# A change to a kernel

A Trainium2 kernel in raw Bass. Each change is traced through the code before it is run; then its result is given, and at the end why.

## The inputs

From the reference program:

~~~python
kernel_name = 'mk_seq_preln_d2_jaxref_r8_3d6d4e'
~~~

The reference program's inputs, by name, type and shape:

~~~text
L0_attn_x: float32 [1, 2048, 128]
L0_attn_w_qkv: float32 [384, 128]
L0_attn_w_proj: float32 [128, 128]
L0_attn_q_norm_w: float32 [8]
L0_attn_k_norm_w: float32 [8]
L0_ffn_w_freq_real: float32 [128, 128]
L0_ffn_w_freq_imag: float32 [128, 128]
L0_ffn_bias: float32 [128]
L1_attn_Wq: float32 [128, 128]
L1_attn_bq: float32 [128]
L1_attn_Wk: float32 [128, 128]
L1_attn_bk: float32 [128]
L1_attn_Wv: float32 [128, 128]
L1_attn_bv: float32 [128]
L1_attn_Wo: float32 [128, 128]
L1_attn_bo: float32 [128]
L1_attn_stdp: float32 [16]
L1_ffn_Wq: float32 [128, 2560]
L1_ffn_Wkv: float32 [128, 5120]
L1_ffn_Ws: float32 [128, 40]
L1_ffn_Wd: float32 [128, 40]
L1_ffn_Wo: float32 [64, 640]
~~~

## The kernel

This version passes the check below. Parts that the changes do not touch are left out, as marked.

~~~python
from contextlib import ExitStack
import numpy as np
import concourse.bass as bass
from concourse import mybir
F32 = mybir.dt.float32
F32R = mybir.dt.float32r
BF16 = mybir.dt.bfloat16
ALU = mybir.AluOpType
ACT = mybir.ActivationFunctionType
AX = mybir.AxisListType
P = 128
T = 2048
NT = T // P
D = 128
CH = 512
NC = T // CH
TPC = CH // P
H0, D0 = 16, 8
GH = 4
NG = H0 // GH
H1, E1, D1 = 8, 5, 64
TOP = 3
LN_EPS = 1e-5
RMS_EPS = 1e-6
NEG = -1e30
NP0, NP1 = 6, 5
NS = 2
NR = 2
LOW = -3e38
M1 = NT // 2
U1 = NC * M1
ACC = 6
# ... lines 33 to 67 left out
        start, step = u - U1 + PROJ1[0], (PROJ1[1] - PROJ1[0]) / NT
# ... lines 69 to 89 left out
def paced(preparation, units):
    places = {("q2", 0, c): MAX0[c] for c in range(NC)}
    places |= {("q2", g, NC - 1): units * g + MAX0[-1] for g in range(1, NG)}
    at, knots, costs = 0.0, [(0.0, -30.0)], []
    for step, cost in preparation:
        if step in places:
            knots.append((at, places[step]))
        costs.append(at)
        at += cost
    return [(float(np.interp(a, *zip(*knots))), step) for a, (step, _) in zip(costs, preparation)]
def merge(preparation, units, foreground):
    seq, i = [], 0
    for u in range(2 * units):
        while i < len(preparation) and preparation[i][0] < u / 2:
            seq.append(preparation[i][1])
            i += 1
        seq += foreground(u // 2, u % 2)
    assert i == len(preparation)
    return seq
class Ring:
    def __init__(self, banks, seq, by_dve, by_act):
        self.banks = banks
        self.turn, self.read, self.by_act, self.order = {}, {}, by_act, []
        counts = {True: 0, False: 0}
        for step in seq:
            if step[0] in by_dve + by_act:
                a = step[0] in by_act
                counts[a] += 1
                self.turn[step], self.read[step] = len(self.order), counts[a]
                self.order.append(step)
    def bank(self, step):
        return self.banks[self.turn[step] % len(self.banks)]
def build(nc, A):
    ctx = ExitStack()
    with ctx:
        def sem(name):
            return ctx.enter_context(nc.semaphore(name))
        def sbuf(stack, name, shape, dt=F32):
            return stack.enter_context(nc.sbuf_tensor(name, shape, dt))
        ps = ctx.enter_context(nc.psum_tensor("ps", [P, 8, CH], F32))
        x = sbuf(ctx, "x", [P, NT, D])
        ident = sbuf(ctx, "ident", [P, P])
# ... lines 132 to 137 left out
        oT = sbuf(ctx, "oT", [P, 2, CH])
        fold = sbuf(ctx, "fold", [P, D1])
        ones = sbuf(ctx, "ones", [P, 1])
        wout = sbuf(ctx, "wout", [P, 3, D])
        small = ExitStack()
        sm = lambda name, shape, dt=F32: sbuf(small, name, shape, dt)
        wgate = sm("wgate", [P, 2, H1 * E1])
        wlin = sm("wlin", [P, 4, D])
        blin = sm("blin", [P, 3, D])
        bqcol = sm("bqcol", [P, 1])
        stdp = sm("stdp", [P, 3, H0])
        blockm = sm("blockm", [P, D])
        bd = sm("bd", [P, 2, D])
        bsum = sm("bsum", [P, H0])
        lden = sm("lden", [P, 2, TPC, H0])
        small.close()
        relu = sbuf(ctx, "relu", [P, NR, CH])
        kd = sbuf(ctx, "kd", [P, NC // 2, CH], F32R)
        sq2 = sbuf(ctx, "sq2", [P, TPC, D1 + 1])
        l0 = ExitStack()
        s0 = lambda name, shape, dt=F32: sbuf(l0, name, shape, dt)
        identb = s0("identb", [P, P], BF16)
        masksb = s0("masksb", [P, 2, P], BF16)
        wqkv = s0("wqkv", [P, 3 * D])
        wproj = s0("wproj", [P, D])
        normw = s0("normw", [P, 2, D0])
        rope = s0("rope", [P, NT, 2, D0 // 2])
        mix = s0("mix", [P, P])
        bias0 = s0("bias0", [P, D])
        ms = s0("ms", [P, NT, 2 * H0])
        mxp = s0("mxp", [P, TPC, GH, NC])
        mx = s0("mx", [P, TPC, GH])
        rden = s0("rden", [P, TPC, GH])
        stageq = s0("stageq", [P, NT, GH, 32])
        stagek = s0("stagek", [P, NT, GH, 32])
        stagev = s0("stagev", [P, 2, NT, GH, 32])
        qT = s0("qT", [P, 2, T], F32R)
        early = ExitStack()
        se = lambda name, shape, dt=F32: sbuf(early, name, shape, dt)
        masks = se("masks", [P, 2, P])
        dft = se("dft", [P, 2, P])
        ndft = se("ndft", [P, P])
        wfreq = se("wfreq", [P, 2, P])
        ab = se("ab", [P, 2, P])
        early.close()
        pbuf0 = s0("pbuf0", [P, NP0, 2, CH])
        xn = s0("xn", [P, NT, D])
        xnT = s0("xnT", [P, T])
        linear = ExitStack()
        lt = sbuf(linear, "lt", [P, 2, 2, CH])
        aT = sbuf(linear, "aT", [P, T])
        a_n = sbuf(linear, "a_n", [P, NT, D])
        linear.close()
        qkv = s0("qkv", [P, NT, 3 * D])
        linear = ExitStack()
# ... lines 193 to 201 left out
        kM = (kM0, kM1)
# ... lines 203 to 242 left out
        s_load = sem("s_load")
# ... lines 244 to 258 left out
        s_ms = sem("s_ms")
        s_rms = sem("s_rms")
        s_roped = sem("s_roped")
        s_stagek = sem("s_stagek")
        s_stageq = sem("s_stageq")
        s_stagev = sem("s_stagev")
        s_turn0 = sem("s_turn0")
        s_read0d = sem("s_read0d")
        s_read0a = sem("s_read0a")
        s_turn1 = sem("s_turn1")
        s_read1d = sem("s_read1d")
        s_read1a = sem("s_read1a")
        s_m = sem("s_m")
        s_sc = sem("s_sc")
        s_exp = sem("s_exp")
        s_av = sem("s_av")
        s_oT = sem("s_oT")
        s_pj = sem("s_pj")
        s_res = sem("s_res")
        s_mixw = sem("s_mixw")
        s_mixc = sem("s_mixc")
        s_gaddv = sem("s_gaddv")
        s_xl = sem("s_xl")
        s_sig = sem("s_sig")
        s_rank = sem("s_rank")
        s_lin = sem("s_lin")
        s_lind = sem("s_lind")
        s_lina = sem("s_lina")
        s_lden = sem("s_lden")
        s_at = sem("s_at")
        s_aT = sem("s_aT")
# ... lines 290 to 294 left out
        s_gadd = sem("s_gadd")
        s_hi1 = sem("s_hi1")
        s_st1 = sem("s_st1")
        s_kd = sem("s_kd")
        s_m1 = sem("s_m1")
        s_sc1 = sem("s_sc1")
        s_exp1 = sem("s_exp1")
        s_av1 = sem("s_av1")
        s_den1 = sem("s_den1")
        s_den1s = sem("s_den1s")
        s_oT1 = sem("s_oT1")
        s_z = sem("s_z")
        STEPS0 = [(c, jt) for c in range(NC) for jt in range(TPC * (c + 1))]
        N0 = len(STEPS0)
        LAST0 = [TPC * (c + 1) * (c + 2) // 2 for c in range(NC)]
        def foreground0(u, half):
            if half == 0:
                return [("S", u)] if u < 2 * N0 * NG else []
            seq = []
            k = (u - 3) // 2
            if u % 4 == 1 and 0 <= k < N0 * NG:
                seq += [("V", k - 1), ("V", k)]
                if k % N0 + 1 in LAST0:
                    seq.append(("O", k // N0, LAST0.index(k % N0 + 1)))
            k = u // 2 - 4
            if u % 2 and 0 <= k < N0 * NG and k % N0 + 1 in LAST0:
                seq.append(("F", k // N0, LAST0.index(k % N0 + 1)))
            return seq
        def foreground1(u, half):
            seq = [("S", 2 * u + half)] if u < U1 * H1 else []
            if half == 0:
# ... lines 326 to 351 left out
        NORM = {step: i for i, step in enumerate(
# ... lines 353 to 356 left out
        ring0 = Ring(RING0, SEQ0, ("max", "F", "pj", "mix", "lin"), ("k", "q", "q2", "at", "lt", "lt2"))
# ... lines 358 to 361 left out
        def wait_read(eng, ring, step):
            a, d = (s_read0a, s_read0d) if ring is ring0 else (s_read1a, s_read1d)
            eng.wait_ge(a if step[0] in ring.by_act else d, ring.read[step])
        def wait_turn(eng, ring, step):
            eng.wait_ge(s_turn0 if ring is ring0 else s_turn1, ring.turn[step] + 1)
        def diag(c, jt):
            return max(0, P * (jt - TPC * c))
        def wait_experts(eng, m):
            if m < NT and m % 2:
                eng.wait_ge(s_gaddv, (m + 1) // 2)
            else:
                eng.wait_ge(s_gadd, m // 2 + 1 if m < NT else m - NT // 2 + 1)
        PAIRS = {r: slice((r - 1) * (2 * E1 - r) // 2, r * (2 * E1 - r - 1) // 2) for r in range(1, E1)}
        def ranks(eng, order_after, a):
# ... lines 376 to 387 left out
        first, rest = slice(0, GH), slice(GH, H0)
        def heads(i, hs):
            n = hs.stop - hs.start
            hh = slice(H0 * i + hs.start, H0 * i + hs.stop)
            a = qkv[:, :, 0:2 * D].rearrange("p n (h d) -> p n h d", d=D0)[:, :, hh, :]
            w = normw[:, i, :].unsqueeze(1).unsqueeze(1).to_broadcast([P, NT, n, D0])
            cos, sin = (rope[:, :, r, :].unsqueeze(2).to_broadcast([P, NT, n, D0 // 2]) for r in range(2))
            return a, ms[:, :, hh], tmp[:, :, hh, :], w, cos, sin
        def norm_and_rotate(eng, order_after, hs):
            half = D0 // 2
            parts = [heads(i, hs) for i in range(2)]
            for a, m, t, w, cos, sin in parts:
                ins = eng.tensor_tensor(a, a, m.unsqueeze(3).to_broadcast(list(a.shape)), ALU.mult)
            order_after(ins)
            for a, m, t, w, cos, sin in parts:
                ins = eng.tensor_tensor(a, a, w, ALU.mult)
            order_after(ins)
            for a, m, t, w, cos, sin in parts:
                eng.tensor_tensor(t[:, :, :, 0:half], a[:, :, :, 0:half], sin, ALU.mult)
                ins = eng.tensor_tensor(t[:, :, :, half:D0], a[:, :, :, half:D0], sin, ALU.mult)
            order_after(ins)
            for a, m, t, w, cos, sin in parts:
                eng.tensor_tensor(a[:, :, :, 0:half], a[:, :, :, 0:half], cos, ALU.mult)
                ins = eng.tensor_tensor(a[:, :, :, half:D0], a[:, :, :, half:D0], cos, ALU.mult)
            order_after(ins)
            for a, m, t, w, cos, sin in parts:
                eng.tensor_tensor(a[:, :, :, 0:half], a[:, :, :, 0:half], t[:, :, :, half:D0], ALU.subtract)
                ins = eng.tensor_tensor(a[:, :, :, half:D0], a[:, :, :, half:D0], t[:, :, :, 0:half], ALU.add)
            return ins
        block = ctx.enter_context(nc.Block())
        @block.sync
        def _(sp):
            sp.dma_start(x[:], A["x"].rearrange("(n p) d -> p n d", p=P)).then_inc(s_load, 16)
            sp.dma_start(ident[:], A["ident"]).then_inc(s_load, 16)
            sp.dma_start(wqkv[:], A["wqkvT"]).then_inc(s_load, 16)
            sp.dma_start(normw[:, 0, :], A["qnw"].partition_broadcast(P)).then_inc(s_load, 16)
            sp.dma_start(normw[:, 1, :], A["knw"].partition_broadcast(P)).then_inc(s_load, 16)
            sp.dma_start(rope[:], A["rope"].rearrange("(n p) a f -> p n a f", p=P)).then_inc(s_load, 16)
            sp.dma_start(masks[:], A["masks"].rearrange("a p q -> p a q")).then_inc(s_load, 16)
            sp.dma_start(wproj[:], A["wprojT"]).then_inc(s_load, 16)
            sp.dma_start(dft[:], A["dft"].rearrange("a p q -> p a q")).then_inc(s_load, 16)
            sp.dma_start(wfreq[:, 0, :], A["wre"]).then_inc(s_load, 16)
            sp.dma_start(wfreq[:, 1, :], A["wim"]).then_inc(s_load, 16)
            sp.dma_start(bias0[:], A["bias0"].partition_broadcast(P)).then_inc(s_load, 16)
            for i, name in enumerate(["lWq", "lWk", "lWv", "lWo"]):
                sp.dma_start(wlin[:, i, :], A[name]).then_inc(s_load1, 16)
            for i, name in enumerate(["lbk", "lbv", "lbo"]):
                sp.dma_start(blin[:, i, :], A[name].partition_broadcast(P)).then_inc(s_load1, 16)
            sp.dma_start(bqcol[:], A["lbq"].rearrange("(p a) -> p a", a=1)).then_inc(s_load1, 16)
            sp.dma_start(stdp[:, 0, :], A["stdp"].partition_broadcast(P)).then_inc(s_load1, 16)
            sp.dma_start(blockm[:], A["blockm"]).then_inc(s_load1, 16)
            sp.dma_start(wgate[:, 0, :], A["Ws"]).then_inc(s_load1, 16)
            sp.dma_start(wgate[:, 1, :], A["Wd"]).then_inc(s_load1, 16)
            for i in range(3):
                r = min(P, E1 * D1 - P * i)
                sp.dma_start(wout[0:r, i, :], A["Wo"][P * i:P * i + r, :]).then_inc(s_load1, 16)
            sp.dma_start(fold[:], A["fold"]).then_inc(s_load1, 16)
            sp.wait_ge(s_res, NC)
            for h in range(H1):
                if h:
                    sp.wait_ge(s_wh, 3 * h)
                c0 = h * E1 * D1
                sp.dma_start(wraw[:, 0, :], A["Wq"][:, c0:c0 + E1 * D1]).then_inc(s_w, 16)
                for i in range(2):
                    c1 = i * H1 * E1 * D1 + c0
                    sp.dma_start(wraw[:, 1 + i, :], A["Wkv"][:, c1:c1 + E1 * D1]).then_inc(s_w, 16)
            out_v = A["out"].rearrange("(n p) d -> p n d", p=P)
            for c in range(NC):
                wait_read(sp, ring1, ("y", TPC * (c + 1) - 1))
                sp.dma_start(out_v[:, TPC * c:TPC * (c + 1), :], x[:, TPC * c:TPC * (c + 1), :]).then_inc(s_out, 16)
            sp.wait_ge(s_out, 16 * NC)
        @block.tensor
        def _(pe):
            def transpose_tiles(src, ready, count):
                for c in range(NC):
                    pe.wait_ge(ready, count(c))
                    for i in range(TPC):
                        n = TPC * c + i
                        mm = pe.transpose(ps[:, c, P * i:P * (i + 1)], src[:, n, :], ident[:])
                    mm.then_inc(s_tp, 1)
            pe.wait_ge(s_load, 16 * 12)
            transpose_tiles(xn, s_xn, lambda c: c + 1)
            for n in range(NT):
# ... lines 471 to 473 left out
                pe.matmul(ps[:, 4 + n % 4, 0:3 * D], xnT[:, P * n:P * (n + 1)], wqkv[:],
                          start=True, stop=True).then_inc(s_qkv, 1)
            pe.wait_ge(s_qkvev, NT)
            pe.wait_ge(s_const, 1)
            pe.matmul(ps[:, 0, 0:P], wfreq[:, 0, :], dft[:, 0, :], start=True, stop=False)
            pe.matmul(ps[:, 0, 0:P], wfreq[:, 1, :], dft[:, 1, :], start=False, stop=True)
            pe.matmul(ps[:, 1, 0:P], wfreq[:, 1, :], dft[:, 0, :], start=True, stop=False)
            pe.matmul(ps[:, 1, 0:P], wfreq[:, 0, :], ndft[:], start=False, stop=True).then_inc(s_mixw, 1)
            pe.wait_ge(s_mixc, 1)
            pe.matmul(ps[:, 2, 0:P], ab[:, 0, :], dft[:, 0, :], start=True, stop=False)
            pe.matmul(ps[:, 2, 0:P], ab[:, 1, :], ndft[:], start=False, stop=True).then_inc(s_mixw, 1)
            pe.wait_ge(s_mixc, 2)
            def take(ring, step):
                turn = ring.turn[step]
                if turn >= len(ring.banks):
                    wait_read(pe, ring, ring.order[turn - len(ring.banks)])
                return ring.bank(step)
            def chunk_transposes(ring, step, src, rows=P):
                b = take(ring, step)
                for i in range(TPC):
                    mm = pe.transpose(ps[0:rows, b, P * i:P * (i + 1)], src(i), ident[:])
                return mm
            for step in SEQ0:
# ... lines 497 to 500 left out
                    chunk_transposes(ring0, step, lambda i: stagek[:, TPC * c + i, :, :].rearrange(
                        "p h r -> p (h r)")).then_inc(s_turn0, 1)
                elif kind in ("q", "q2"):
                    _, g, c = step
                    pe.wait_ge(s_stageq, g + 1)
                    if kind == "q2":
                        pe.wait_ge(s_m, NC * g + c + 1)
                    chunk_transposes(ring0, step, lambda i: stageq[:, TPC * c + i, :, :].rearrange(
                        "p h r -> p (h r)")).then_inc(s_turn0, 1)
                elif kind == "max":
                    _, g, c, i, b, h, n = step
                    bank = take(ring0, step)
                    wait_read(pe, ring0, ("q", g, c))
                    wait_read(pe, ring0, ("k", g, b))
                    w = P * (i + 1) if b == c else CH
                    for a in range(n):
                        it = TPC * c + i
                        mm = pe.matmul(ps[:, bank, w * a:w * (a + 1)], qT[:, g % 2, P * it:P * (it + 1)],
                                       kM[g % 2][:, h + a, CH * b:CH * b + w], start=True, stop=b < c)
                        if b == c:
                            mm = pe.matmul(ps[:, bank, w * (a + 1) - P:w * (a + 1)], identb[:], masksb[:, 0, :],
                                           start=False, stop=True)
                    mm.then_inc(s_turn0, 1)
                elif kind == "S":
                    u = step[1]
                    g, (c, jt) = u // (2 * N0), STEPS0[u // 2 % N0]
                    off = diag(c, jt)
                    if u >= NS:
                        pe.wait_ge(s_exp, u - NS + 1)
                    wait_read(pe, ring0, ("q2", g, c))
                    wait_read(pe, ring0, ("k", g, c))
                    for i in range(2):
                        h = 2 * (u % 2) + i
                        b = 2 * (u % NS) + i
                        mm = pe.matmul(ps[:, b, off:CH], kM[g % 2][:, h, P * jt:P * (jt + 1)],
                                       qT[:, g % 2, CH * c + off:CH * (c + 1)], start=True, stop=jt < TPC * c)
                        if jt >= TPC * c:
                            mm = pe.matmul(ps[:, b, off:off + P], identb[:], masksb[:, 1, :], start=False, stop=True)
                    mm.then_inc(s_sc, 1)
                elif kind == "V":
                    k = step[1]
                    g, (c, jt) = k // N0, STEPS0[k % N0]
                    off = diag(c, jt)
                    pe.wait_ge(s_stagev, g + 1)
                    pe.wait_ge(s_exp, 2 * k + 2)
                    if jt == 0 and g * NC + c:
                        pe.wait_ge(s_oT, g * NC + c)
                    for h in range(GH):
                        u = 2 * k + h // 2
                        mm = pe.matmul(ps[32 * h:32 * h + 32, ACC, off:CH], stagev[:, g % 2, jt, h, :],
                                       pbuf0[:, u % NP0, h % 2, off:CH], start=jt == 0, stop=jt == TPC * (c + 1) - 1,
                                       tile_position=(0, 32 * h))
                    mm.then_inc(s_av, 1)
                elif kind == "F":
                    _, g, c = step
                    m = g * NC + c
                    pe.wait_ge(s_oT, m + 1)
                    chunk_transposes(ring0, step,
                                     lambda i: oT[:, m % 2, P * i:P * (i + 1)]).then_inc(s_turn0, 1)
                elif kind in ("at", "lt", "lt2"):
                    c = step[1]
                    if kind == "at":
                        wait_read(pe, ring0, ("F", NG - 1, c))
                    else:
                        pe.wait_ge(s_xn, NC + NORM["sd" if kind == "lt" else "sd2", c] + 1)
                    chunk_transposes(ring0, step, lambda i: xn[:, TPC * c + i, :]).then_inc(s_turn0, 1)
                elif kind == "lin":
# ... lines 568 to 580 left out
                elif kind in ("pj", "mix"):
                    c = step[1]
                    b = take(ring0, step)
                    wait_read(pe, ring0, ("at" if kind == "pj" else "lt", c))
                    for i in range(TPC):
                        n = TPC * c + i
# ... lines 587 to 595 left out
            def numerators(c):
                if c >= 1:
                    pe.wait_ge(s_lden, c)
                for i in range(TPC):
                    n = TPC * c + i
                    pe.matmul(ps[:, c, P * i:P * (i + 1)], qfT[:, P * n:P * (n + 1)], bd[:, 0, :],
                              start=True, stop=True)
                    mm = pe.matmul(ps[:, 5, H0 * i:H0 * (i + 1)], qfT[:, P * n:P * (n + 1)], bsum[:],
                                   start=True, stop=True)
                mm.then_inc(s_lin, 1)
# ... lines 606 to 618 left out
            def transposes3(c):
                pe.wait_ge(s_xn, NC + NORM["sd3", c] + 1)
                for i in range(TPC):
                    mm = pe.transpose(ps[:, c, P * i:P * (i + 1)], xn[:, TPC * c + i, :], ident[:])
                mm.then_inc(s_tp, 1)
            def logits(c):
                pe.wait_ge(s_xnT, NC + c + 1)
                for i in range(TPC):
                    n = TPC * c + i
                    mm = pe.matmul(ps[:, 4 + c, 80 * i:80 * (i + 1)], xnT[:, P * n:P * (n + 1)],
                                   wgate[:, :, :].rearrange("p a f -> p (a f)"), start=True, stop=True)
                mm.then_inc(s_g1, 1)
# ... lines 631 to 643 left out
            for step in SEQ1:
                kind = step[0]
                if kind == "proj":
# ... lines 647 to 652 left out
                    pe.matmul(o, xh[:, t], wl[:, j, :], start=False, stop=False)
                    pe.matmul(o, xl[:, t], wh[:, j, :], start=False, stop=True).then_inc(s_turn1, 1)
                elif kind == "t":
                    _, h, c, w = step
                    pe.wait_ge(s_st1, NC * h + c + 1)
                    src = (sk1, sk2, sq1)[w]
                    chunk_transposes(ring1, step, lambda i: src[:, i, :], D1 if w == 1 else P).then_inc(s_turn1, 1)
                elif kind in ("dif", "max"):
                    _, h, it, p = step
# ... lines 662 to 668 left out
                    pe.matmul(ps[:, bank, :], q1T[:, h % 2, P * it:P * (it + 1)], keys,
                              start=True, stop=True).then_inc(s_turn1, 1)
                elif kind == "q2":
                    _, h, c = step
                    pe.wait_ge(s_m1, NC * h + c + 1)
                    chunk_transposes(ring1, step, lambda i: sq2[:, i, 0:D1 + 1], D1 + 1).then_inc(s_turn1, 1)
                elif kind == "S":
# ... lines 676 to 684 left out
                    pe.matmul(ps[:, i, :], k2T[0:D1 + 1, h % 2, t], q2T[0:D1 + 1, h % 2, q],
                              start=False, stop=True).then_inc(s_sc1, 1)
                elif kind == "V":
                    u = step[1]
# ... lines 689 to 730 left out
        def _(act):
# ... lines 732 to 750 left out
            for step in SEQ0:
                kind = step[0]
                if kind in ("k", "q", "q2"):
                    _, g, c = step
                    wait_turn(act, ring0, step)
                    if g >= 2:
                        act.wait_ge(s_sc, 2 * N0 * (g - 1))
                    b = ring0.bank(step)
                    if kind == "k":
# ... lines 760 to 769 left out
                elif kind == "S":
# ... lines 771 to 773 left out
                    if u >= NP0:
                        act.wait_ge(s_av, (u - NP0) // 2 + 1)
                    b = 2 * (u % NS)
                    nc.scalar.activation(pbuf0[:, u % NP0, :, off:CH], ps[:, b:b + 2, off:CH], ACT.Exp,
                                         scale=float(D0) ** -0.5).then_inc(s_exp, 1)
                elif kind == "O":
                    _, g, c = step
                    m = g * NC + c
                    act.wait_ge(s_av, N0 * g + LAST0[c])
                    if m >= 2:
                        wait_turn(act, ring0, ("F", (m - 2) // NC, (m - 2) % NC))
# ... lines 785 to 802 left out
            def tokens(c):
                act.wait_ge(s_tp, NC + c + 1)
                q = slice(CH * c, CH * (c + 1))
                nc.scalar.activation(xh[:, q], ps[:, c, :], ACT.Copy)
                nc.scalar.activation(xnT[:, q], ps[:, c, :], ACT.Copy).then_inc(s_xnT, 1)
# ... lines 808 to 821 left out
            for step in SEQ1:
# ... lines 823 to 830 left out
                elif kind == "hi":
# ... lines 832 to 836 left out
                    if h or c:
                        wait_turn(act, ring1, ("t", h, c - 1, 2) if c else ("t", h - 1, NC - 1, 2))
                    nc.scalar.activation(sk1[:].rearrange("p n (a d) -> p n a d", a=2).bitcast(F32R),
                                         h_qk[:, 1, tiles, :].unsqueeze(2).to_broadcast([P, TPC, 2, D1]), ACT.Copy)
# ... lines 841 to 852 left out
                elif kind == "dif":
                    i = SLOT1[step[1:]]
                    wait_turn(act, ring1, step)
                    if i >= NR:
                        wait_read(act, ring1, ("max", *PAIR1[i - NR]))
                    nc.scalar.activation(relu[:, i % NR, :], ps[:, ring1.bank(step), :],
                                         ACT.Relu).then_inc(s_read1a, 1)
# ... lines 860 to 889 left out
        def _(dve):
            v = nc.vector
            order = [0]
            def link(ins):
                order[0] += 1
                ins.then_inc(s_dve, 1)
                dve.wait_ge(s_dve, order[0])
            def statistics(first, count):
                for n in range(first, first + count):
                    ins = v.bn_stats(stats[:, n, :], x[:, n, :])
                link(ins)
                for n in range(first, first + count):
                    ins = v.bn_aggr(meanvar[:, n, :], stats[:, n, :])
                ins.then_inc(s_mv, 1)
            def norm(first, count):
                for n in range(first, first + count):
                    ins = v.tensor_scalar(xn[:, n, :], x[:, n, :], meanvar[:, n, 0:1], rstd[:, n:n + 1],
                                          ALU.subtract, ALU.mult)
                    if n % TPC == TPC - 1:
                        ins.then_inc(s_xn, 1)
            v.memset(eps[:, 0:1], LN_EPS)
            v.memset(eps[:, 1:2], RMS_EPS)
            v.memset(ones[:], 1.0)
            dve.wait_ge(s_load, 16 * 12)
            statistics(0, NT)
            dve.wait_ge(s_std, 1)
            link(v.reciprocal(rstd[:], std[:]))
            norm(0, NT)
            v.tensor_copy(identb[:], ident[:])
            v.tensor_copy(masksb[:], masks[:])
            v.tensor_scalar(ndft[:], dft[:, 1, :], -1.0, None, ALU.mult).then_inc(s_const, 1)
            dve.wait_ge(s_qkvev, NT)
            def squares(hs):
                for i in range(2):
                    a, _, t, _, _, _ = heads(i, hs)
                    ins = v.tensor_tensor(t, a, a, ALU.mult)
                link(ins)
                for i in range(2):
                    _, m, t, _, _, _ = heads(i, hs)
                    ins = v.tensor_reduce(m, t, AX.X, ALU.add)
                ins.then_inc(s_ms, 1)
            squares(first)
            dve.wait_ge(s_rms, 1)
            for i in range(2):
                m = heads(i, first)[1]
# ... lines 935 to 938 left out
            for step in SEQ0:
# ... lines 940 to 957 left out
                    ins.then_inc(s_ms, 1)
                elif kind == "stageq":
                    g = step[1]
                    if g:
                        wait_turn(dve, ring0, ("q2", g - 1, NC - 1))
                    gq = qkv[:, :, 32 * g:32 * (g + 1)].rearrange("p n (h d) -> p n h d", d=D0)
                    v.tensor_copy(stageq[:, :, :, 2 * D0:3 * D0].bitcast(F32R), gq)
                    v.tensor_copy(stageq[:, :, :, 0:D0].bitcast(F32R), gq)
                    link(v.memset(stageq[:, :, :, 24:25], 0.0))
                    v.tensor_tensor(stageq[:, :, :, D0:2 * D0], gq, stageq[:, :, :, 0:D0],
                                    ALU.subtract).then_inc(s_stageq, 1)
                elif kind == "max":
                    _, g, c, i, b, h, n = step
                    wait_turn(dve, ring0, step)
                    w = P * (i + 1) if b == c else CH
                    v.tensor_reduce(mxp[:, i, h:h + n, b],
                                    ps[:, ring0.bank(step), 0:w * n].rearrange("p (h k) -> p h k", h=n),
                                    AX.X, ALU.max).then_inc(s_read0d, 1)
                    last = step
                elif kind == "m":
                    _, g, c = step
                    wait_read(dve, ring0, last)
                    if g or c:
                        dve.wait_ge(s_m, NC * g + c)
                    link(v.tensor_reduce(mx[:], mxp[:, :, :, 0:c + 1], AX.X, ALU.max))
                    v.tensor_scalar(stageq[:, TPC * c:TPC * (c + 1), :, 24:25].bitcast(F32R), mx[:].unsqueeze(3),
                                    -1.0, None, ALU.mult).then_inc(s_m, 1)
                elif kind == "F":
                    _, g, c = step
                    wait_turn(dve, ring0, step)
                    if g or c:
                        wait_read(dve, ring0, ("F", g, c - 1) if c else ("F", g - 1, NC - 1))
                    o = ps[:, ring0.bank(step), :].rearrange("p (n h r) -> p n h r", n=TPC, h=GH)
                    link(v.reciprocal(rden[:].unsqueeze(3), o[:, :, :, D0:D0 + 1]))
                    dst = xn[:, TPC * c:TPC * (c + 1), 32 * g:32 * (g + 1)].rearrange("p n (h d) -> p n h d", d=D0)
                    v.tensor_tensor(dst, o[:, :, :, 0:D0], rden[:].unsqueeze(3).to_broadcast([P, TPC, GH, D0]),
                                    ALU.mult).then_inc(s_read0d, 1)
                elif kind in ("pj", "mix"):
                    c = step[1]
                    xc = x[:, TPC * c:TPC * (c + 1), :]
                    wait_turn(dve, ring0, step)
                    v.tensor_tensor(xc, ps[:, ring0.bank(step), :].rearrange("p (n d) -> p n d", n=TPC), xc,
                                    ALU.add).then_inc(s_read0d, 1)
                    wait_read(dve, ring0, step)
                    if kind == "mix":
                        v.tensor_tensor(xc, xc, bias0[:].unsqueeze(1).to_broadcast([P, TPC, D]),
                                        ALU.add).then_inc(s_res, 1)
                        dve.wait_ge(s_res, c + 1)
                    statistics(TPC * c, TPC)
                elif kind in ("ln", "ln2"):
                    c = step[1]
                    wait_read(dve, ring0, ("at" if kind == "ln" else "lt", c))
                    dve.wait_ge(s_rstd, NORM["sd" + kind[2:], c] + 1)
                    norm(TPC * c, TPC)
                elif kind == "lin":
                    i = step[1]
                    wait_turn(dve, ring0, step)
                    if i == 0:
                        dve.wait_ge(s_stagev, NG)
                        dve.wait_ge(s_sc, 2 * N0 * (NG - 1))
                        dve.wait_ge(s_load1, 16 * 16)
                        v.memset(vf[:, :, D:D + 1], 1.0)
# ... lines 1020 to 1023 left out
                    if i % 3 == 0:
                        v.tensor_scalar(lt[:, i % 2, 0, :], ps[:, b, :], bqcol[:, 0:1], 0.0, ALU.add, ALU.min)
                        v.tensor_scalar(lt[:, i % 2, 1, :], ps[:, b, :], bqcol[:, 0:1], 0.0, ALU.add,
                                        ALU.max).then_inc(s_read0d, 1)
                        continue
                    n = TPC * (i // 3) + 2 * (i % 3 - 1)
# ... lines 1030 to 1032 left out
                    v.tensor_tensor(z1, kv[:, :, 0, :], bk, ALU.add)
                    v.tensor_tensor(vf[:, n:n + 2, 0:D], kv[:, :, 1, :], bv, ALU.add).then_inc(s_read0d, 1)
                    wait_read(dve, ring0, step)
                    link(v.tensor_scalar(z0, z1, 0.0, None, ALU.min))
                    v.tensor_scalar(z1, z1, 0.0, None, ALU.max).then_inc(s_lq, 1)
                elif kind == "el":
                    i = step[1]
# ... lines 1040 to 1044 left out
                    else:
# ... lines 1046 to 1048 left out
                        z0, z1 = (lt[:, i % 2, a, 0:2 * D].rearrange("p (n d) -> p n d", n=2) for a in range(2))
                    v.tensor_tensor(out, z0, z1, ALU.add).then_inc(s_lind, 1)
            link(v.tensor_scalar(stdp[:, 1, :], stdp[:, 1, :], 1.0, None, ALU.add))
            link(v.reciprocal(stdp[:, 2, :], stdp[:, 1, :]))
# ... lines 1053 to 1061 left out
            def quotients(c):
                dve.wait_ge(s_lin, 2 + c)
                ld = lden[:, c % 2]
                v.tensor_scalar(ld, ps[:, 5, 0:TPC * H0].rearrange("p (n h) -> p n h", n=TPC), 1e-6, None,
                                ALU.add).then_inc(s_lden, 1)
                dve.wait_ge(s_lden, c + 1)
                link(v.reciprocal(ld, ld))
                v.tensor_tensor(a_n[:, TPC * c:TPC * (c + 1), :].rearrange("p n (h d) -> p n h d", d=D0),
                                ps[:, c, :].rearrange("p (n h d) -> p n h d", n=TPC, h=H0),
                                ld.unsqueeze(3).to_broadcast([P, TPC, H0, D0]), ALU.mult).then_inc(s_lind, 1)
            def residual(c):
                dve.wait_ge(s_pj, c + 1)
                xc = x[:, TPC * c:TPC * (c + 1), :]
                ins = v.tensor_tensor(xc, ps[:, 6 + c % 2, :].rearrange("p (n d) -> p n d", n=TPC), xc, ALU.add)
                ins.then_inc(s_res, 1)
                dve.wait_ge(s_res, NC + c + 1)
                link(v.tensor_tensor(xc, xc, blin[:, 2, :].unsqueeze(1).to_broadcast([P, TPC, D]), ALU.add))
                statistics(TPC * c, TPC)
# ... lines 1080 to 1108 left out
            for step in SEQ1:
# ... lines 1110 to 1112 left out
                elif kind == "proj":
# ... lines 1114 to 1121 left out
                    if m < NT and m % 2 and j == 2:
                        wait_read(dve, ring1, step)
                        g = gt[:, m % 2].rearrange("p j e d -> p j d e")
                        v.tensor_reduce(h_qk[:, :, n, :], g[:, 0:2], AX.X, ALU.add)
                        v.tensor_reduce(h_v[:, 0, n, :], g[:, 2], AX.X, ALU.add).then_inc(s_gaddv, 1)
                elif kind == "lo":
                    _, h, c = step
# ... lines 1129 to 1133 left out
                elif kind == "max":
                    _, h, it, p = step
                    above = relu[:, SLOT1[h, it, p] % NR, :]
                    wait_turn(dve, ring1, step)
                    wait_read(dve, ring1, ("dif", h, it, p))
                    v.tensor_tensor_reduce(above, ps[:, ring1.bank(step), :], above, 1.0, LOW, ALU.add, ALU.max,
                                           accum_out=mxp1[:, it % TPC, p:p + 1]).then_inc(s_read1d, 1)
                    last = step
                elif kind == "m":
# ... lines 1143 to 1153 left out
                elif kind == "D":
# ... lines 1155 to 1163 left out
                    else:
                        dve.wait_ge(s_den1, u)
                        v.tensor_tensor(dn, dn, w, ALU.add).then_inc(s_den1, 1)
                elif kind == "F":
                    m = step[1]
# ... lines 1169 to 1174 left out
                    v.tensor_tensor(on[:], ps[:, b, 0:TPC * D1].rearrange("p (n d) -> p n d", n=TPC),
                                    rd1[:].unsqueeze(2).to_broadcast([P, TPC, D1]), ALU.mult).then_inc(s_read1d, 1)
                elif kind == "y":
                    n = step[1]
                    wait_turn(dve, ring1, step)
                    v.tensor_tensor(x[:, n, :], ps[:, ring1.bank(step), 0:D], x[:, n, :],
                                    ALU.add).then_inc(s_read1d, 1)
        @block.gpsimd
        def _(pool):
            g_ = nc.gpsimd
            order = [0]
            def link(ins):
                order[0] += 1
                ins.then_inc(s_pool, 1)
                pool.wait_ge(s_pool, order[0])
            g_.memset(stageq[:, :, :, 24:32], 0.0)
            g_.memset(stagek[:, :, :, 24:25], 1.0)
            g_.memset(stagek[:, :, :, 25:32], 0.0)
            g_.memset(stagev[:, :, :, :, D0:D0 + 1].rearrange("p b n h r -> p (b n h) r"), 1.0)
            g_.memset(stagev[:, :, :, :, D0 + 1:32].rearrange("p b n h r -> p (b n h) r"), 0.0)
            g_.memset(power[:], -0.5)
            g_.memset(kM0[:].bitcast(F32), 0.0).then_inc(s_pconst, 1)
            pool.wait_ge(s_pconst, 1)
            pool.wait_ge(s_qkvev, NT)
            def deviation(step):
                tiles = slice(TPC * step[1], TPC * (step[1] + 1))
                pool.wait_ge(s_mv, 2 + NORM[step])
                link(g_.tensor_scalar(rstd[:, tiles], meanvar[:, tiles, 1], LN_EPS, None, ALU.add))
                g_.tensor_tensor(rstd[:, tiles], rstd[:, tiles], power[:], ALU.pow).then_inc(s_rstd, 1)
            for step in SEQ0:
                if step == ("rest", 1):
                    pool.wait_ge(s_ms, 3)
                    norm_and_rotate(g_, link, rest).then_inc(s_roped, 1)
                    pool.wait_ge(s_roped, 1)
                    g_.memset(kM1[:].bitcast(F32), 0.0).then_inc(s_pconst, 1)
                    pool.wait_ge(s_pconst, 2)
                elif step[0] == "stagek":
                    g = step[1]
                    if g >= 2:
                        pool.wait_ge(s_av, N0 * (g - 1))
                    gv = qkv[:, :, 2 * D + 32 * g:2 * D + 32 * (g + 1)].rearrange("p n (h d) -> p n h d", d=D0)
                    g_.tensor_copy(stagev[:, g % 2, :, :, 0:D0], gv).then_inc(s_stagev, 1)
                    pool.wait_ge(s_stagev, g + 1)
                elif step[0] in ("sd", "sd2"):
                    deviation(step)
            for c in range(NC):
                deviation(("sd3", c))
            for c in range(NC):
                pool.wait_ge(s_xnT, NC + c + 1)
                q = slice(CH * c, CH * (c + 1))
                g_.tensor_tensor(xl[:, q], xnT[:, q], xh[:, q].bitcast(F32), ALU.subtract).then_inc(s_xl, 1)
            pool.wait_ge(s_xl, NC)
            pool.wait_ge(s_g2, NC)
            pool.wait_ge(s_sig, 1)
            ranks(g_, link, 0).then_inc(s_rank, 1)
            link(g_.memset(z[:], 0.0))
            for step in SEQ1:
                if step[0] == "w":
                    h = step[1]
                    for j in range(3):
                        pool.wait_ge(s_whi, 3 * h + j + 1)
                        g_.tensor_tensor(wl[:, j, :], wraw[:, j, :], wh[:, j, :].bitcast(F32),
                                         ALU.subtract).then_inc(s_wh, 1)
                elif step[0] == "proj" and step[3] == 2:
                    _, h, n, _j = step
                    m = NT * h + n
                    if m < NT and m % 2:
                        continue
                    wait_read(pool, ring1, step)
                    if h and n == 0:
                        pool.wait_ge(s_st1, NC * h)
                    if h >= 2 and n == 0:
                        pool.wait_ge(s_av1, U1 * (h - 1))
                    t = gt[:, m % 2]
                    link(g_.tensor_tensor(gs[:], t[:, :, 0:2, :], t[:, :, 2:4, :], ALU.add))
                    link(g_.tensor_tensor(gsum[:], gs[:, :, 0, :], gs[:, :, 1, :], ALU.add))
                    g_.tensor_tensor(h_qk[:, :, n, :], gsum[:, 0:2, :], t[:, 0:2, 4, :], ALU.add)
                    g_.tensor_tensor(h_v[:, h % 2, n, :], gsum[:, 2, :], t[:, 2, 4, :], ALU.add).then_inc(s_gadd, 1)
                elif step[0] == "kd":
                    _, h, p = step
                    wait_read(pool, ring1, ("t", h, 2 * p + 1, 0))
                    if h:
                        wait_turn(pool, ring1, ("dif", h - 1, NT - 1, p))
                    a, b = (k1T[:, h % 2, CH * (2 * p + i):CH * (2 * p + i + 1)].bitcast(F32) for i in range(2))
                    g_.tensor_tensor(kd[:, p, :], a, b, ALU.subtract).then_inc(s_kd, 1)
                elif step[0] == "D":
                    u = step[1]
                    mc, m = u // M1, u % M1
                    if m == M1 - 1:
                        pool.wait_ge(s_den1, u + 1)
                        dn = den[:, mc % 2, 0, :]
                        g_.tensor_tensor(dn, dn, den[:, mc % 2, 1, :], ALU.add).then_inc(s_den1s, 1)
                elif step[0] == "F":
                    mc = step[1]
                    h, c = mc // NC, mc % NC
                    wait_read(pool, ring1, step)
                    tiles = slice(TPC * c, TPC * (c + 1))
                    g_.tensor_tensor(onm[:], on[:].unsqueeze(2).to_broadcast([P, TPC, E1, D1]),
                                     maskd[:, tiles, h, :].unsqueeze(3).to_broadcast([P, TPC, E1, D1]),
                                     ALU.mult).then_inc(s_z, 1)
                    pool.wait_ge(s_z, 2 * mc + 1)
                    g_.tensor_tensor(z[:, tiles], z[:, tiles], onm[:], ALU.add).then_inc(s_z, 1)
                    pool.wait_ge(s_z, 2 * mc + 2)
_INPUTS = {
    "x": "L0_attn_x", "qnw": "L0_attn_q_norm_w", "knw": "L0_attn_k_norm_w", "wre": "L0_ffn_w_freq_real",
    "wim": "L0_ffn_w_freq_imag", "bias0": "L0_ffn_bias", "lbq": "L1_attn_bq", "lbk": "L1_attn_bk",
    "lbv": "L1_attn_bv", "lbo": "L1_attn_bo", "stdp": "L1_attn_stdp", "Ws": "L1_ffn_Ws", "Wd": "L1_ffn_Wd",
    "Wq": "L1_ffn_Wq", "Wkv": "L1_ffn_Wkv",
}
_TRANSPOSED = {"wqkvT": "L0_attn_w_qkv", "wprojT": "L0_attn_w_proj", "lWq": "L1_attn_Wq", "lWk": "L1_attn_Wk",
               "lWv": "L1_attn_Wv", "lWo": "L1_attn_Wo"}
def constants():
    f32 = np.float32
    freqs = (f32(32.0) ** (-np.arange(0, D0, 2, dtype=f32) / f32(D0))).astype(f32)
    ang = (np.arange(T, dtype=f32)[:, None] * freqs[None, :]).astype(f32).astype(np.float64)
    a = 2 * np.pi * (np.outer(np.arange(D), np.arange(D)) % D) / D
    i, j = np.arange(P)[:, None], np.arange(P)[None, :]
    return {
        "ident": np.eye(P, dtype=f32),
        "rope": np.stack([np.cos(ang), np.sin(ang)], 1).astype(f32),
        "masks": np.stack([np.where(j > i, NEG, 0.0), np.where(i > j, NEG, 0.0)]).astype(f32),
        "dft": np.stack([np.cos(a), np.sin(a)]).astype(f32),
        "blockm": (i // D0 == j // D0).astype(f32),
        "fold": np.concatenate([np.eye(D1), np.eye(D1)]).astype(f32),
    }
def kernel(**inputs):
    import concourse.bacc as _bacc
    from concourse.bass_utils import run_bass_kernel_spmd as _run
    arrays = {k: np.ascontiguousarray(inputs[v]) for k, v in _INPUTS.items()}
    arrays["x"] = arrays["x"].reshape(T, D)
    arrays |= {k: np.ascontiguousarray(np.asarray(inputs[v]).T) for k, v in _TRANSPOSED.items()}
    wo = np.asarray(inputs["L1_ffn_Wo"]).reshape(D1, E1, D).transpose(1, 0, 2)
    arrays["Wo"] = np.ascontiguousarray(wo).reshape(E1 * D1, D)
    arrays |= constants()
    nc = _bacc.Bacc("TRN2", target_bir_lowering=False, num_devices=1)
    aps = {k: nc.dram_tensor(f"in_{k}", a.shape, mybir.dt.from_np(a.dtype), kind="ExternalInput").ap()
           for k, a in arrays.items()}
    aps["out"] = nc.dram_tensor("out_0", (T, D), F32, kind="ExternalOutput").ap()
# ... lines 1313 to 1316 left out
~~~

## The check

Each version is built for the chip and then run in the instruction-level simulator with its race detector on. The run must end, and the outputs must be finite and agree with the reference within bounds. A version can fail by a data race, a semaphore race, a deadlock, NaN or inf, wrong values, a read of memory that it has not written, or a refusal by the build. The simulator fills memory that was never written with NaN and refuses most reads of bytes that still belong to an earlier tile. The race detector takes semaphore waits and drains, with what follows from them, as order. Queue order serves between TensorE's matmuls and transposes, except in the row-tile case below; on another engine it does not order a compute instruction's write after an earlier compute instruction's read, whatever the distance. It also counts as data races, when nothing orders them, two engines on one PSUM bank and 32-partition quadrant, reads included; two matmuls from different row tiles of one tiling mode into one bank and quadrant; and two Pool instructions in which different Q7 cores both read or both write the same 16 partitions, the cores being counted from each operand's start partition. A wait on an engine's compute instruction covers its earlier compute instructions. Most reads of SBUF or PSUM bytes last written under another tensor's name are refused, padding included.

## Change 1, to the kernel above

~~~diff
--- before.py
+++ after.py
@@ -157,7 +157,7 @@
         l0 = ExitStack()
         s0 = lambda name, shape, dt=F32: sbuf(l0, name, shape, dt)
         identb = s0("identb", [P, P], BF16)
-        masksb = s0("masksb", [P, 2, P], BF16)
+        maskb = s0("maskb", [P, CH], BF16)
         wqkv = s0("wqkv", [P, 3 * D])
         wproj = s0("wproj", [P, D])
         normw = s0("normw", [P, 2, D0])
@@ -174,7 +174,7 @@
         qT = s0("qT", [P, 2, T], F32R)
         early = ExitStack()
         se = lambda name, shape, dt=F32: sbuf(early, name, shape, dt)
-        masks = se("masks", [P, 2, P])
+        mask = se("mask", [P, CH])
         dft = se("dft", [P, 2, P])
         ndft = se("ndft", [P, P])
         wfreq = se("wfreq", [P, 2, P])
@@ -271,6 +271,7 @@
         s_m = sem("s_m")
         s_sc = sem("s_sc")
         s_exp = sem("s_exp")
+        s_tri = sem("s_tri")
         s_av = sem("s_av")
         s_oT = sem("s_oT")
         s_pj = sem("s_pj")
@@ -307,6 +308,8 @@
         STEPS0 = [(c, jt) for c in range(NC) for jt in range(TPC * (c + 1))]
         N0 = len(STEPS0)
         LAST0 = [TPC * (c + 1) * (c + 2) // 2 for c in range(NC)]
+        TRI0 = {u: i for i, u in enumerate(u for u in range(2 * N0 * NG)
+                                           if STEPS0[u // 2 % N0][1] >= TPC * STEPS0[u // 2 % N0][0])}
         def foreground0(u, half):
             if half == 0:
                 return [("S", u)] if u < 2 * N0 * NG else []
@@ -423,7 +426,7 @@
             sp.dma_start(normw[:, 0, :], A["qnw"].partition_broadcast(P)).then_inc(s_load, 16)
             sp.dma_start(normw[:, 1, :], A["knw"].partition_broadcast(P)).then_inc(s_load, 16)
             sp.dma_start(rope[:], A["rope"].rearrange("(n p) a f -> p n a f", p=P)).then_inc(s_load, 16)
-            sp.dma_start(masks[:], A["masks"].rearrange("a p q -> p a q")).then_inc(s_load, 16)
+            sp.dma_start(mask[:], A["mask"]).then_inc(s_load, 16)
             sp.dma_start(wproj[:], A["wprojT"]).then_inc(s_load, 16)
             sp.dma_start(dft[:], A["dft"].rearrange("a p q -> p a q")).then_inc(s_load, 16)
             sp.dma_start(wfreq[:, 0, :], A["wre"]).then_inc(s_load, 16)
@@ -513,13 +516,15 @@
                     wait_read(pe, ring0, ("q", g, c))
                     wait_read(pe, ring0, ("k", g, b))
                     w = P * (i + 1) if b == c else CH
+                    it = TPC * c + i
                     for a in range(n):
-                        it = TPC * c + i
                         mm = pe.matmul(ps[:, bank, w * a:w * (a + 1)], qT[:, g % 2, P * it:P * (it + 1)],
-                                       kM[g % 2][:, h + a, CH * b:CH * b + w], start=True, stop=b < c)
-                        if b == c:
-                            mm = pe.matmul(ps[:, bank, w * (a + 1) - P:w * (a + 1)], identb[:], masksb[:, 0, :],
-                                           start=False, stop=True)
+                                       kM[g % 2][:, h + a, CH * b:CH * b + w], start=a == 0, stop=True,
+                                       skip_group_check=n > 1)
+                    if n > 1:
+                        mm = pe.matmul(ps[:, bank, 0:w * n].rearrange("p (a k) -> p a k", a=n)[:, :, w - P:w], identb[:],
+                                       maskb[:, CH - P:CH].unsqueeze(1).to_broadcast([P, n, P]),
+                                       start=False, stop=True, skip_group_check=True)
                     mm.then_inc(s_turn0, 1)
                 elif kind == "S":
                     u = step[1]
@@ -533,9 +538,7 @@
                         h = 2 * (u % 2) + i
                         b = 2 * (u % NS) + i
                         mm = pe.matmul(ps[:, b, off:CH], kM[g % 2][:, h, P * jt:P * (jt + 1)],
-                                       qT[:, g % 2, CH * c + off:CH * (c + 1)], start=True, stop=jt < TPC * c)
-                        if jt >= TPC * c:
-                            mm = pe.matmul(ps[:, b, off:off + P], identb[:], masksb[:, 1, :], start=False, stop=True)
+                                       qT[:, g % 2, CH * c + off:CH * (c + 1)], start=True, stop=True)
                     mm.then_inc(s_sc, 1)
                 elif kind == "V":
                     k = step[1]
@@ -543,6 +546,8 @@
                     off = diag(c, jt)
                     pe.wait_ge(s_stagev, g + 1)
                     pe.wait_ge(s_exp, 2 * k + 2)
+                    if jt >= TPC * c:
+                        pe.wait_ge(s_tri, TRI0[2 * k + 1] + 1)
                     if jt == 0 and g * NC + c:
                         pe.wait_ge(s_oT, g * NC + c)
                     for h in range(GH):
@@ -916,7 +921,7 @@
             link(v.reciprocal(rstd[:], std[:]))
             norm(0, NT)
             v.tensor_copy(identb[:], ident[:])
-            v.tensor_copy(masksb[:], masks[:])
+            v.tensor_copy(maskb[:], mask[:])
             v.tensor_scalar(ndft[:], dft[:, 1, :], -1.0, None, ALU.mult).then_inc(s_const, 1)
             dve.wait_ge(s_qkvev, NT)
             def squares(hs):
@@ -970,9 +975,13 @@
                     _, g, c, i, b, h, n = step
                     wait_turn(dve, ring0, step)
                     w = P * (i + 1) if b == c else CH
-                    v.tensor_reduce(mxp[:, i, h:h + n, b],
-                                    ps[:, ring0.bank(step), 0:w * n].rearrange("p (h k) -> p h k", h=n),
-                                    AX.X, ALU.max).then_inc(s_read0d, 1)
+                    sc = ps[:, ring0.bank(step), 0:w * n]
+                    if b == c and n == 1:
+                        v.tensor_tensor_reduce(sc, sc, maskb[:, CH - w:CH], 1.0, LOW, ALU.add, ALU.max,
+                                               accum_out=mxp[:, i, h, b:b + 1]).then_inc(s_read0d, 1)
+                    else:
+                        v.tensor_reduce(mxp[:, i, h:h + n, b], sc.rearrange("p (h k) -> p h k", h=n),
+                                        AX.X, ALU.max).then_inc(s_read0d, 1)
                     last = step
                 elif kind == "m":
                     _, g, c = step
@@ -1201,8 +1210,16 @@
                 pool.wait_ge(s_mv, 2 + NORM[step])
                 link(g_.tensor_scalar(rstd[:, tiles], meanvar[:, tiles, 1], LN_EPS, None, ALU.add))
                 g_.tensor_tensor(rstd[:, tiles], rstd[:, tiles], power[:], ALU.pow).then_inc(s_rstd, 1)
+            zero = g_.to_reg(0.0)
             for step in SEQ0:
-                if step == ("rest", 1):
+                if step[0] == "S" and step[1] in TRI0:
+                    u = step[1]
+                    off = diag(*STEPS0[u // 2 % N0])
+                    pool.wait_ge(s_exp, u + 1)
+                    p = pbuf0[:, u % NP0, :, off:off + P]
+                    g_.affine_select(p, p, [[0, 2], [1, P]], ALU.is_ge, zero, base=0,
+                                     channel_multiplier=-1).then_inc(s_tri, 1)
+                elif step == ("rest", 1):
                     pool.wait_ge(s_ms, 3)
                     norm_and_rotate(g_, link, rest).then_inc(s_roped, 1)
                     pool.wait_ge(s_roped, 1)
@@ -1292,7 +1309,7 @@
     return {
         "ident": np.eye(P, dtype=f32),
         "rope": np.stack([np.cos(ang), np.sin(ang)], 1).astype(f32),
-        "masks": np.stack([np.where(j > i, NEG, 0.0), np.where(i > j, NEG, 0.0)]).astype(f32),
+        "mask": np.concatenate([np.zeros((P, CH - P)), np.where(j > i, NEG, 0.0)], 1).astype(f32),
         "dft": np.stack([np.cos(a), np.sin(a)]).astype(f32),
         "blockm": (i // D0 == j // D0).astype(f32),
         "fold": np.concatenate([np.eye(D1), np.eye(D1)]).astype(f32),
~~~

### Trace

1. The hunks in order.
- `masksb` [P,2,P] bf16 (512 B) becomes `maskb` [P,CH] bf16 (1024 B) in `l0`.
- `masks` (1024 B) becomes `mask` [P,CH] (2048 B) in `early`.
- There is a new semaphore `s_tri` and a new dictionary `TRI0`.
- The sync queue loads `mask`.
- PE "max": only the first head has start, and one batched mask matmul runs for n > 1.
- PE "S": the mask matmul goes.
- PE "V": adds a wait on `s_tri`.
- DVE setup copies `mask` to `maskb`.
- DVE "max": n == 1 on the diagonal uses `tensor_tensor_reduce` with an in-place PSUM output.
- Pool: `affine_select` on `pbuf0` for each diagonal S.
- `constants` supplies "mask".

2. Names and first writes. `mask` arrives by `sp.dma_start(mask[:], A["mask"]).then_inc(s_load, 16)`, still the same number of loads, so `16 * 12` holds. `constants` gives 128×(384+128), which is [128,512]. `v.tensor_copy(maskb[:], mask[:])` writes all 1024 B. The following `ndft` instruction increments `s_const`, PE waits `s_const` 1, and a wait covers that engine's earlier instructions. DVE itself reads `maskb` only after `wait_turn`, which comes from PE after that wait, and the `link` in `squares` lies between as well.

3. Does the larger `early` break its alias with `pbuf0`? New bytes: mask 2048, dft 1024, ndft 512, wfreq 1024, ab 1024, total 5632. `pbuf0` has 6 × 4096 = 24576 B, so early covers slot 0 and part of slot 1. Exp 0 and 1 write these only after `s_sc`. PE's first S follows `pe.wait_ge(s_mixc, 2)` and the `s_const` wait, so the copy of `mask` has finished, and PE's reads of `ab` precede S in PE's queue. Covered.

4. PE "max", n > 1. A bank has 512 columns, so w·n ≤ 512. For b < c, w is 512 and n can only be 1. On the diagonal, i=0 gives w=128 with n up to 4, i=1 gives w=256 with n up to 2, and i=2,3 give n=1. Hence n > 1 implies b == c, and the new condition `if n > 1` masks nothing off the diagonal.
Bits, for i=0, n=4: head 0 with start clears the bits of the whole bank over four quadrants and sets columns 0:128. Heads 1 to 3 write 128:256, 256:384, 384:512 without start, find clear bits and overwrite. This is the idiom the Trainium skill's PSUM page gives for disjoint columns. The mask matmul then finds all bits set and adds. For i=1, n=2, the output is columns 128:256 and 384:512, the last P of each w, correct for the diagonal tile. The moving operand is [P,n,P] with step 0 over n, at most 512 columns, and the output shape matches.

5. DVE "max", n == 1 diagonal. i=2: w=384, `maskb[:, 128:512]` is 256 zeros followed by the triangle; i=3: w=512, 384 zeros followed by it. Row p masks j > p, as before. Operand legality: one PSUM input, one SBUF input, fp32 output to PSUM, and accumulator `mxp[:, i, h, b:b + 1]` of [P,1]. The PSUM page forbids two PSUM inputs and narrow writes; neither occurs. The later "max" of layer 1 uses the same scale, seed and operators.
Does the new write to PSUM race? PE's next use of the bank goes through `take`, which waits the `s_read0d` count this instruction raises. An earlier DVE access to the bank is followed by PE's wait, PE's matmul and `wait_turn`, so the write is ordered by semaphores rather than by queue order. `mxp` is read under `wait_read(dve, ring0, last)` and that read is inside `link`, so the next group's write is ordered.

6. Unmasked S through exp. ACT writes `pbuf0[:, u % NP0, :, off:CH]`. Future keys are now exponentiated against the causal maximum. With q and k RMS-normalised over 8 dimensions the dot product is about 8 in magnitude for weights near 1, so the exponent is at most about 16 × 0.354 = 5.7: finite. In addition, the select replaces rather than multiplies.
Select geometry: partitions are keys in tile jt, columns off:off+128 are queries of the same tile. The value is 0 − p + k, kept when ≥ 0, so query ≥ key. The removed mask was `np.where(i > j, NEG, 0.0)`, key above query. These agree. The pattern [[0,2],[1,128]] matches the [P,2,128] operand.

7. Order on `pbuf0`. Counts: N0 = 4+8+12+16 = 40, 16 diagonal steps per group, 32 entries, 128 in all. First: u=0, `s_exp` ≥ 1, `s_tri` becomes 1. V(0) waits `s_exp` 2 and `s_tri` TRI0[1]+1 = 2. Middle: k=4 is (c=1, jt=0), off-diagonal, no wait. k=8 is jt=4, the first diagonal of c=1: u=16,17 have indices 8,9, wait 10. Last: k=159, u=319, index 127, wait 128. ACT's exp(u+6) waits `s_av` u//2+1, that is V(u//2), which waited for the select. So the slot cannot be overwritten before the select. Only Pool raises `s_tri`, one at a time. Successive selects all start at partition 0, so each Q7 core keeps to its own partitions.

8. Deadlock through Pool's program order? Pool now stops at each diagonal S and also at `stagek`, which waits `s_av` N0·(g−1). If `stagek` of g=2 stood before S(79), Pool would wait for V(39), which needs the select of u=79 behind it. The printed pacing puts ("q2", g, 3) at `units * g + MAX0[-1]`. With 80 units a group, what follows the last q2 of group 1 lies past 80 + MAX0[-1]. Group 2 preparation likely takes place around that, which puts `stagek` past u=79, and for g=3 past 160 against u=159. The preparation list and MAX0 are left out, so this is not exact; ACT's "k" for g=2 likewise waits `s_sc` 80 and PE's S(u) needs exp(u−2), so that step, though not `stagek` itself, already had to stand past S(77).
Foreground: V(2m−1) follows S(4m+1), and its selects (4m−1 at most) are earlier on Pool. Exp(4m+4) needs V(2m−1), also earlier. No cycle there.

9. Other Pool waits: "rest" needs `s_ms` 3 from DVE, "sd" needs `s_mv` from DVE's residual steps. Both are sequence consumers of DVE steps that naturally come before them. Selects add no backward edge.

10. Space. `l0` grows 512 B; early stays inside `pbuf0`. The visible sum is large (qkv 24576, qT 16384, two kM of 32768, stages 32768, pbuf0 24576 and so on, somewhat over 210000 B with the permanent tensors), against about 208 KiB. Lines 132 to 137 and 193 to 242 are left out, so the total cannot be formed, and neither can the effect of a 512 B shift on layer 1 aliases. Open, but no printed line shows an overflow.

11. `g_.to_reg(0.0)` runs once on Pool before use, and `affine_select` touches SBUF only, so Pool's PSUM ban is respected. The Trainium skill does not say more about this instruction.

12. Weighing: the riskiest new access is Pool's in-place rewrite of `pbuf0`, closed before V by `pe.wait_ge(s_tri, TRI0[2 * k + 1] + 1)` and after it by ACT's `s_av` wait. Remaining doubts are the unseen sequence position of `stagek` and the tight SBUF total. The forecast is that the version passes.

Verdict before the run: it passes the check (chance of passing: 77 in 100).

### Result

The version produced NaN or inf.

~~~text
NonfiniteError: dt.float32@ps_set:[[4096, 128], [1, 1024]]_acted has 44 nonfinite elements, 0.0335693359375%
~~~

## Trying a fix

The message names an activation result over PSUM, 128 partitions by 1024 columns, with 44 nonfinite elements: 44/131072 is 0.0335693359375%. That footprint fits the layer-0 Exp over two banks with `off` 0, so likely a first diagonal tile, `jt == TPC * c`. The change deleted the S matmul with `masksb[:, 1, :]`, so Exp now sees future keys, while -`mx` covers causal keys only. Above a raw difference of about 250, times 0.354 about 88.7, fp32 exp overflows. Step 6 assumed weights near 1; likely they are larger. `affine_select` comes after the Exp, too late. The diagonal block needs an upper bound before Exp. A DVE minimum in PSUM leaves masking off TensorE and causal scores alone; a larger maximum could underflow causal terms.

~~~diff
--- before.py
+++ after.py
@@ -273,4 +273,5 @@
         s_exp = sem("s_exp")
         s_tri = sem("s_tri")
+        s_clip = sem("s_clip")
         s_av = sem("s_av")
         s_oT = sem("s_oT")
@@ -779,4 +780,6 @@
                     if u >= NP0:
                         act.wait_ge(s_av, (u - NP0) // 2 + 1)
+                    if u in TRI0:
+                        act.wait_ge(s_clip, TRI0[u] + 1)
                     b = 2 * (u % NS)
                     nc.scalar.activation(pbuf0[:, u % NP0, :, off:CH], ps[:, b:b + 2, off:CH], ACT.Exp,
@@ -962,4 +965,11 @@
                         ins = v.reciprocal(m, m)
                     ins.then_inc(s_ms, 1)
+                elif kind == "S" and step[1] in TRI0:
+                    u = step[1]
+                    off = diag(*STEPS0[u // 2 % N0])
+                    dve.wait_ge(s_sc, u + 1)
+                    b = 2 * (u % NS)
+                    sc = ps[:, b:b + 2, off:off + P]
+                    v.tensor_scalar(sc, sc, 100.0, None, ALU.min).then_inc(s_clip, 1)
                 elif kind == "stageq":
                     g = step[1]
~~~

The bound 100 caps the exponent near 35.4, so every Exp result is finite before `affine_select` zeroes future keys; causal scores lie near or below 0 and stay unchanged. `s_sc` orders the minimum after TensorE, `s_clip` orders Exp after it, and `s_exp` guards bank reuse. The counts reach 128, one per `TRI0` entry. The new risk is DVE stopping at each diagonal S: a left-out wait on a later step could deadlock. The printed waits look backward, so passing is likely. Chance of passing: 80 in 100.

The patched version passed the check.

The run confirms that the nonfinite values came from diagonal blocks: only those were bounded, and Exp came out finite. It does not show the size of the weights; the patched version was not run on a chip. It is a cure, with masking still off TensorE in "S". If the select truly selects, it zeroes every element that the minimum lowers, so V reads the same values with the minimum as without it. What it gives up: Exp on diagonal steps now waits for a DVE pass, and DVE's queue stops at each of them.

## Why change 1 failed

Subtracting a row maximum keeps exp from overflowing only for scores that the maximum covers; any other score needs a mask or a bound before the exp. The rule comes from the code's arithmetic. Before the change, the triangle matmul on `ps[:, b, off:off + P]`, issued before `s_sc` rose, gave that.

On a chip the select would replace those elements with zero if it truly selects, so harm there is unclear; not run.

The trace in hindsight. Step 6 went wrong. It asked the right question, "Future keys are now exponentiated against the causal maximum", then closed it with "for weights near 1, so the exponent is at most about 16 × 0.354 = 5.7: finite". No printed line bounds the weights: `normw` is loaded from the inputs `qnw` and `knw` and multiplies q and k. Only that unchecked assumption excluded an overflow.

Its reassurance that the select "replaces rather than multiplies" concerns the later use in V. The check saw the activation's own output, before any replacement.

Step 12 then ranked the rewrite's ordering as the riskiest point and left the exponent out. The ordering was not what failed: the patched version keeps the select and the `s_tri` waits as they were, and passes. The printed counts in step 7 hold.

To carry over. When a mask moves from before an exp to after it, check that the subtracted maximum also covers the masked scores, or that a clamp or a known bound keeps them below overflow; an assumed size of input weights is no such bound.
